# A change to a kernel

A Trainium2 kernel in raw Bass. Each change is traced through the code before it is run; then its result is given, and at the end why.

## The inputs

The reference program's inputs, by name, type and shape:

~~~text
L0_attn_hidden_states: float32 [8, 256, 256]
L0_attn_w_qkv: float32 [256, 768]
L0_attn_b_qkv: float32 [768]
L0_attn_w_proj: float32 [256, 256]
L0_attn_b_proj: float32 [256]
L0_ffn_router_w: float32 [256, 64]
L0_ffn_router_bias: float32 [64]
L0_ffn_wg: float32 [64, 256, 64]
L0_ffn_wu: float32 [64, 256, 64]
L0_ffn_wd: float32 [64, 64, 256]
L0_ffn_swg: float32 [2, 256, 256]
L0_ffn_swu: float32 [2, 256, 256]
L0_ffn_swd: float32 [2, 256, 256]
L1_attn_W_in: float32 [9248, 256]
L1_attn_conv_w: float32 [512, 1, 4]
L1_attn_conv_b: float32 [512]
L1_attn_A_log: float32 [32]
L1_attn_D_param: float32 [512]
L1_attn_dt_bias: float32 [32]
L1_attn_W_out: float32 [256, 512]
L1_ffn_W0: float32 [1024, 256]
L1_ffn_bias0: float32 [1024]
L1_ffn_W1: float32 [256, 1024]
L1_ffn_bias1: float32 [256]
~~~

## The kernel

This version passes the check below. Parts that the changes do not touch are left out, as marked.

~~~python
from contextlib import ExitStack
import concourse.bass as bass
from concourse import mybir
F32 = mybir.dt.float32
F32R = mybir.dt.float32r
BF16 = mybir.dt.bfloat16
F16 = mybir.dt.float16
ALU = mybir.AluOpType
ACT = mybir.ActivationFunctionType
AX = mybir.AxisListType
P = 128
D = 256
KD = D // P
B, S = 8, 256
NT = B * S // P
TOK = B * S
EPS = 1e-5
NH, HD = 16, 16
FE, TOPK = 64, 4
BIG = 3.0e38
SH, SHD, SN = 32, 16, 128
DI = SH * SHD
NC = DI // P
CHUNK = 512
NCH = TOK // CHUNK
TPC = CHUNK // P
# ... lines 27 to 33 left out
        self.bank, self.held, self.kept = 0, [[], []], 0
    def next_stage(self):
        self.bank = 1 - self.bank
        for sem in self.held[self.bank]:
# ... lines 38 to 43 left out
    def sem(self, name):
        self.count += 1
        held = self.held[self.bank]
        held.append(self.nc.alloc_semaphore(f"{name}_{self.count}", num=BANKS[self.bank][len(held)]))
        return held[-1]
# ... lines 49 to 52 left out
        def sb(name, shape, dt=F32):
            self.count += 1
            return ctx.enter_context(self.nc.sbuf_tensor(f"{name}_{self.count}", shape, dt))
# ... lines 56 to 73 left out
def flat(ap):
    return ap.rearrange("p a b -> p (a b)")
# ... lines 76 to 80 left out
STACK = SHIFT + PARTS
VW = 2 * HD
FRONT = NT // NCH
FSEQS = FRONT // 2
def stage_front(chip, x, xh, xl, ident, vpad, qk_dram, stack, consts, ins):
# ... lines 86 to 89 left out
    PARTBUFS = 3
    with ExitStack() as ctx:
        sb, pb = chip.memory(ctx)
# ... lines 93 to 106 left out
        turned = [pb(f"turned{n}", [P, KD, S]) for n in range(2)]
# ... lines 108 to 115 left out
        loaded, raw_loaded, split_done = chip.sem("loaded"), chip.sem("raw_loaded"), chip.sem("split_done")
# ... lines 117 to 127 left out
        with nc.Block() as block:
# ... lines 129 to 156 left out
            def _(pool):
# ... lines 158 to 167 left out
                def lowest(n):
                    _, mid, low = (parts[:, n % PARTBUFS, m, :] for m in split_order(n))
# ... lines 170 to 183 left out
            def _(pe):
# ... lines 185 to 194 left out
                def project(n):
                    c, blk = n // NB, n % NB
                    if n >= 3:
                        pe.wait_ge(qk_whole, n - 2)
                    if blk == 0:
                        pe.wait_ge(lo_ready, (c + 1) * FSEQS)
                    terms = [(w, a, k) for k in range(KD) for w, a in ((wh, xh), (wh, xl), (wl, xh))]
                    for m, (w, a, k) in enumerate(terms):
                        last = nc.tensor.matmul(pq[n % 3][:], w[:, k, blk * P:(blk + 1) * P],
                                                a[:, k, c * CHUNK:(c + 1) * CHUNK],
                                                start=(m == 0), stop=(m == len(terms) - 1))
                    last.then_inc(qk_done, 1)
# ... lines 207 to 262 left out
            def _(dve):
# ... lines 264 to 295 left out
                def keep(t):
# ... lines 297 to 302 left out
                    for odd in range(2):
                        at = odd * (VW + HD)
# ... lines 305 to 327 left out
HALF = NH // 2
# ... lines 329 to 331 left out
ROOM = 6
# ... lines 333 to 349 left out
def chunk_at(block, first):
    g, at = divmod(block - first, 4)
# ... lines 352 to 355 left out
        last = nc.vector.bn_aggr(moments[:, kind, i, :], norms["stats"][:, kind, i, :])
# ... lines 357 to 368 left out
def load_stack(sp, qk_dram, stack, in_loaded, u):
    seq, k = u // 2, u % 2
    for side in range(2):
        for run in RUNS:
            r, z, at = run[side]
# ... lines 374 to 376 left out
def stage_attention(chip, x, vpad, qk_dram, stack, consts, router, y, rows, norms, ident, blank, fill, xs_clear, ins):
# ... lines 378 to 381 left out
    with ExitStack() as ctx:
        sb, pb = chip.memory(ctx)
        wproj, bproj, identb, mask, reach = (consts[n] for n in ("wproj", "bproj", "identb", "causal_add", "reach"))
        ones = sb("ones", [P, 2, VW])
        masked = sb("masked", [P, 2, 3 * P])
# ... lines 387 to 398 left out
        loaded, in_loaded = consts["loaded"], consts["in_loaded"]
# ... lines 400 to 403 left out
        turned, exped, pv_done = chip.sem("turned"), chip.sem("exped"), chip.sem("pv_done")
# ... lines 405 to 420 left out
        with nc.Block() as block:
            @block.sync
            def _(sp):
# ... lines 424 to 440 left out
                for name in ("bias", "sums", "places"):
                    sp.dma_start(router[name][:], ins["router_" + name]).then_inc(router["loaded"], 16)
# ... lines 443 to 450 left out
                sp.wait_ge(router["loaded"], 3 * 16)
# ... lines 452 to 491 left out
            def _(pe):
                pe.wait_ge(loaded, 6 * 16)
                pe.wait_ge(ones_set, 2)
                def scores(n):
# ... lines 496 to 503 left out
                    nc.tensor.matmul(dst[:, P:3 * P], q[:, P:S], k, start=True, stop=True,
                                     skip_group_check=True).then_inc(scored, 1)
                def scores_turned(n):
# ... lines 507 to 514 left out
                    nc.tensor.matmul(dst[:, 0:P], identb[:], mask[:], start=False, stop=True,
                                     skip_group_check=True)
                    nc.tensor.matmul(dst[:, S:3 * P], k[:, P:S], q[:, P:S], start=True, stop=False,
                                     skip_group_check=True)
                    nc.tensor.matmul(dst[:, S:3 * P], identb[:], mask[:], start=False, stop=True,
                                     skip_group_check=True).then_inc(turned, 1)
                def values(u):
# ... lines 522 to 525 left out
                    for odd in range(2):
                        for m, (lo, col) in enumerate(((0, 0), (P, S))):
                            for side in range(2):
                                for g in range(QUADS):
                                    h = k * HALF + 2 * g + odd
                                    left_side = (vpad[:, 2 * seq + m, h * VW:(h + 1) * VW], ones[:, odd, :])[side]
                                    last = nc.tensor.matmul(
# ... lines 533 to 535 left out
                                        skip_group_check=True)
# ... lines 537 to 545 left out
                def project(seq):
                    pe.wait_ge(normed, 2 * seq + 2)
                    pe.wait_ge(shift_out, min(2 * seq + SECOND + 1, UNITS))
                    if seq:
                        pe.wait_ge(y_ready, seq)
                    for t in range(2):
                        for k in range(KD):
                            last = nc.tensor.matmul(misc[:, t * D:(t + 1) * D], oT[:, seq % 2, k, t * P:(t + 1) * P],
                                                    wproj[:, k, :], start=(k == 0), stop=(k == KD - 1),
                                                    skip_group_check=True)
                    last.then_inc(projected, 1)
# ... lines 557 to 571 left out
            def _(act):
                def hand_over(u):
# ... lines 574 to 576 left out
                    nc.scalar.activation(shift[:], misc[0:2 * HALF, 0:P], ACT.Copy, scale=-1.0).then_inc(shift_out, 1)
                def weigh(n):
                    act.wait_ge(turned, n + 1)
# ... lines 580 to 583 left out
                def high(r):
                    act.wait_ge(raw_loaded[r], 16)
                    src, dst, _ = raw_parts(r)
                    nc.scalar.activation(dst, src, ACT.Copy).then_inc(raw_high, 1)
# ... lines 588 to 607 left out
            def _(dve):
# ... lines 609 to 621 left out
                def invert(u, half):
# ... lines 623 to 626 left out
                    cols = slice(half * P, (half + 1) * P)
                    nc.vector.reciprocal(rinv[:, cols], po[u % 2][:, 1, cols]).then_inc(inverted, 1)
# ... lines 629 to 637 left out
                def low(r):
# ... lines 639 to 661 left out
                dve.wait_ge(loaded, 6 * 16)
# ... lines 663 to 718 left out
def stage_route(chip, x, rows, norms, xh, xl, y, ident, xs, t, ahead, router, ins):
    nc = chip.nc
    chip.next_stage()
    TB = 8
# ... lines 723 to 725 left out
    with ExitStack() as ctx:
        sb, pb = chip.memory(ctx)
# ... lines 728 to 745 left out
        before = sb("before", [P, PARTIES, NE])
# ... lines 747 to 758 left out
        turned = [acc[0][:], acc[1][:], pg[0][:].rearrange("p (k l) -> p k l", l=S)]
# ... lines 760 to 776 left out
        with nc.Block() as block:
# ... lines 778 to 808 left out
            def _(pe):
                def turn(g):
                    for b in (2 * g, 2 * g + 1):
                        if g >= EARLY_NORMS:
                            pe.wait_ge(xn_ready, b - 2 * EARLY_NORMS + 1)
                        if b >= len(turned):
                            pe.wait_ge(lo_ready, b - len(turned) + 1)
# ... lines 816 to 837 left out
                def rank(g):
                    n = g * TPC // TB
                    at = g * TPC % TB
                    last = nc.tensor.matmul(ps[n][:, at:at + TPC, :], sums[:, 0, :], chosen[:, tiles(g), :],
                                            start=(at == 0), stop=False, skip_group_check=True)
                    for j in range(g * TPC, (g + 1) * TPC):
                        to = j + 1 - n * TB
# ... lines 845 to 898 left out
                nc.tensor.matmul(pn[0:1, 2 * P:3 * P], own[:, 0:1], ident[:], start=True, stop=True,
                                 skip_group_check=True).then_inc(owner_turned, 1)
                down(NOW - 1, SHARED - 1)
            @block.scalar
            def _(act):
                def scaled(dst, src, kind, i):
                    return normal(nc, norms, dst, src, kind, i)
                def high_part(b):
                    act.wait_ge(xn_turned, b + 1)
                    nc.scalar.activation(xh[:, :, b * S:(b + 1) * S], turned[b % len(turned)],
                                         ACT.Copy).then_inc(hi_ready, 1)
# ... lines 910 to 935 left out
                for n in range(STEPS):
# ... lines 937 to 943 left out
                    nc.scalar.activation(hh[:, n % 2, :], prod[:, n % 2, :], ACT.Copy).then_inc(hi_done, 1)
                    if n == 1:
                        act.wait_ge(shifted, 1)
                        nc.scalar.activation(flat(expd[:]), flat(logit[:]), ACT.Exp).then_inc(exp_done, 1)
# ... lines 948 to 951 left out
            def _(dve):
# ... lines 953 to 1010 left out
                def find_slots(g):
                    n = g * TPC // TB
                    at = g * TPC % TB
# ... lines 1014 to 1103 left out
def stage_slots(chip, spare, ident, xs, ys, ahead, t, ins):
# ... lines 1105 to 1107 left out
    with ExitStack() as ctx:
        sb, pb = chip.memory(ctx)
# ... lines 1110 to 1117 left out
        py = [[pb(f"py{n}{k}", [P, QUAD, P]) for k in range(KD)] for n in range(2)]
# ... lines 1119 to 1121 left out
        turned = chip.sem("turned")
# ... lines 1123 to 1126 left out
        with nc.Block() as block:
# ... lines 1128 to 1139 left out
            def _(sp):
# ... lines 1141 to 1144 left out
                for i in range(NQ + 2):
                    if i + DEEP < NQ:
                        sp.wait_ge(turned, 2 * (i + 1))
# ... lines 1148 to 1158 left out
            def _(pe):
                def turn(g):
                    pe.wait_ge(x_loaded[g % DEEP], (g // DEEP + 1) * 16)
                    for h in range(2):
# ... lines 1163 to 1168 left out
                        last.then_inc(turned, 1)
# ... lines 1170 to 1210 left out
            def _(act):
                def copy(g):
                    act.wait_ge(turned, 2 * g + 1)
                    if g >= 2:
                        act.wait_ge(up_done, g - 1)
                    nc.scalar.activation(xT[:, g % 2, 0:2, :], pt[0][:], ACT.Copy).then_inc(copied[0], 1)
                copy(0)
                for g in range(NQ + 1):
# ... lines 1219 to 1225 left out
                    if g >= 1:
# ... lines 1227 to 1229 left out
                        nc.scalar.activation(yg[(g - 1) % 2][:, :, 0:P], py[(g - 1) % 2][0][:],
                                             ACT.Copy).then_inc(y_out[0], 1)
            @block.vector
            def _(dve):
                def copy(g):
                    dve.wait_ge(turned, 2 * g + 2)
# ... lines 1236 to 1239 left out
                for g in range(NQ + 1):
# ... lines 1241 to 1249 left out
                        last.then_inc(hid_done, 1)
                    if g >= 1:
                        dve.wait_ge(down_done, g)
                        if g >= 3:
# ... lines 1254 to 1259 stand in the diff
BACK = 2 * TPC
MID_KINDS = 2
def stage_mid(chip, x, y, xh, xl, ys, moe, t, ident, ins):
    nc = chip.nc
    chip.next_stage()
    slots, share = moe["slots"], moe["share"]
    val = t["val"].rearrange("p v (t n) -> p v t n", n=P)
    sh, sl, l_gate, prod, hh, hl = (t["late"][n] for n in ("sh", "sl", "gate", "prod", "hh", "hl"))
    with ExitStack() as ctx:
        sb, pb = chip.memory(ctx)
        back = sb("back", [P, BACK, TOPK, D])
        norms = {n: sb("norm_" + n, shape) for n, shape in (
            ("stats", [P, MID_KINDS, NT, 6]), ("moments", [P, MID_KINDS, NT, 2]), ("power", [P, TPC]),
            ("negmean", [P, MID_KINDS, NT]), ("var", [P, MID_KINDS, NT]), ("rstd", [P, MID_KINDS, NT]),
            ("shift", [P, MID_KINDS, NT]))}
        power, rstd, shift = norms["power"], norms["rstd"], norms["shift"]
# ... lines 1276 to 1282 stand in the diff
        pad = sb("pad", [P, NC, CHUNK // S, TAPS - 1 + S])
        conv = sb("conv", [P, NC, CHUNK // S, S])
        valT = sb("valT", [P, 2, CHUNK])
        gate = sb("gate", [P, 2, CHUNK])
# ... lines 1287 to 1289 left out
        ld_tok = sb("ld_tok", [P, NT, SH])
        turned = [pb(f"turned{n}", [P, KD, S]) for n in range(2)]
# ... lines 1292 to 1294 left out
        pcum = pin[0][:].rearrange("p (t h) -> p t h", h=SH)
        prest = pin[1][:, 0:B * SH].rearrange("p (b h) -> p b h", h=SH)
        pcT = [flat(bank[:])[0:SH, :] for bank in (turned[0], turned[1], pt, turned[0])]
# ... lines 1298 to 1306 left out
        loaded, raw_loaded, split_done = chip.sem("loaded"), chip.sem("raw_loaded"), chip.sem("split_done")
        padded, proj_done, taken = chip.sem("padded"), chip.sem("proj_done"), chip.sem("taken")
# ... lines 1309 to 1329 left out
        with nc.Block() as block:
            @block.sync
            def _(sp):
                sp.dma_start(wraw[:], ins["w_in"]).then_inc(raw_loaded, 16)
                for dst, src in ((tri, "tri"), (chan, "chan"), (dt_bias, "dt_bias"), (rate, "rate_log")):
                    sp.dma_start(dst[:], ins[src]).then_inc(loaded, 16)
# ... lines 1336 to 1354 left out
            def _(pool):
# ... lines 1356 to 1376 left out
                nc.gpsimd.memset(pad[:, :, :, 0:TAPS - 1], 0.0).then_inc(padded, 1)
# ... lines 1378 to 1393 left out
            def _(pe):
# ... lines 1395 to 1404 left out
                def project(c, some):
                    pe.wait_ge(lo_ready, c * 2 + 2)
                    for n in some:
                        blk = order(c)[n]
                        if n < 3:
                            after(pe, taken, c * CB_IN)
                        else:
                            pe.wait_ge(taken, c * CB_IN + (n - 2))
                        for m, (w, a, k) in enumerate(parts):
                            last = nc.tensor.matmul(pin[n % 3][:], w[:, k, blk * P:(blk + 1) * P],
                                                    a[:, k, bass.ts(c, CHUNK)],
                                                    start=(m == 0), stop=(m == len(parts) - 1))
                        last.then_inc(proj_done, 1)
# ... lines 1418 to 1480 left out
                project(LAST, range(3, CB_IN))
                pe.wait_ge(ld_done, 1)
                for c in range(LAST):
                    cumulate(c)
# ... lines 1485 to 1491 stand in the diff
            @block.scalar
            def _(act):
                def normal_rows(g):
                    act.wait_ge(shift_ready, MID_KINDS * g + OF_X + 1)
# ... lines 1496 to 1504 left out
                def high_part(g):
                    for b in range(2 * g, 2 * g + 2):
                        act.wait_ge(xn_turned, b + 1)
                        nc.scalar.activation(xh[:, :, b * S:(b + 1) * S], turned[b % 2][:],
                                             ACT.Copy).then_inc(hi_ready, 1)
# ... lines 1510 to 1540 left out
                def values(c, v):
                    act.wait_ge(val_turned, c * NC + v + 1)
                    nc.scalar.activation(val[:, v, c * TPC:(c + 1) * TPC, :],
                                         pv[v % 2][:].rearrange("p (t n) -> p t n", n=P), ACT.Copy).then_inc(val_out, 1)
                def split(s):
                    act.wait_ge(s_loaded, SHARED * 16)
                    nc.scalar.activation(sh[:, s, :], sraw[s], ACT.Copy).then_inc(s_half, 1)
                def late_step(n):
# ... lines 1549 to 1555 left out
                    nc.scalar.activation(hh[:], prod[:], ACT.Copy).then_inc(l_hi_done, 1)
# ... lines 1557 to 1569 left out
                act.wait_ge(loaded, CONSTS * 16)
                act.wait_ge(padded, 1)
# ... lines 1572 to 1593 left out
                nc.scalar.activation(flat(soft[:]), flat(soft[:]), ACT.Ln, bias=1.0).then_inc(soft_done, 1)
# ... lines 1595 to 1605 left out
            def _(dve):
# ... lines 1607 to 1668 left out
                nc.vector.tensor_copy(flat(wh[:]), flat(wraw[:])).then_inc(split_done, 1)
# ... lines 1670 to 1673 left out
                dve.wait_ge(loaded, CONSTS * 16)
# ... lines 1675 to 1704 left out
                for c in range(NCH):
                    dve.wait_ge(sums_done, c + 1)
                    nc.vector.tensor_copy(cum[:, c * CHUNK:(c + 1) * CHUNK], pcT[c]).then_inc(cum_out, 1)
# ... lines 1708 to 1712 left out
        sb, _ = chip.memory(outer)
# ... lines 1714 to 1719 left out
            "val": sb("val", [P, NC, TOK]),
# ... lines 1721 to 1746 left out
GROUPS = 4
PER = 2 * GROUPS
ORDER = [2 * g + odd for odd in range(2) for g in range(GROUPS)]
BLK_STEPS = NCH * PER
# ... lines 1751 to 1757 stand in the diff
def project_out(nc, bank, z, wout, b):
    rows = bank[:].rearrange("p (i d) -> p i d", d=D)
    for i in range(2):
        for blk in range(NC):
# ... lines 1762 to 1764 left out
def stage_ssm_heads(chip, x, xh, xl, y, t, shared, ins):
# ... lines 1766 to 1768 left out
    val = t["val"].rearrange("p v (t n) -> p v t n", n=P)
    out = t["val"]
    padded = y.rearrange("p t d -> p (t d)").rearrange("p (h t n) -> p h t n", h=PER, n=2 * SHD)
    WCOL = 2 * KD * P
    with ExitStack() as ctx:
# ... lines 1774 to 1782 stand in the diff
        decay = sb("decay", [P, 2, CHUNK])
        grown = sb("grown", [P, 2, BPC, P])
        cS = sb("cS", [P, KEEP, BPC, P])
        mixT = sb("mixT", [P, KEEP, CHUNK])
# ... lines 1787 to 1789 left out
        pick = sb("pick", [P, 2, 2 * SHD])
        none = sb("none", [P, 1])
        early = x.rearrange("p t d -> p (t d)").rearrange("p (h c) -> p h c", c=KD * P)
        pbT, pcT = shared["banks"][1], shared["banks"][2]
        pcb = [pb(f"pcb{n}", [P, CHUNK]) for n in range(2)]
        py = [pb(f"py{n}", [P, CHUNK]) for n in range(2)]
        pstate = pb("pstate", [P, B * SHD])
        psum = pcb + py
        loaded = chip.sem("loaded")
        w_loaded = [chip.sem("w_loaded") for _ in range(2)]
        cum_loaded = [chip.sem("cum_loaded") for _ in range(CUMS)]
        gate_loaded = [chip.sem("gate_loaded") for _ in range(2)]
        w_half, w_split = chip.sem("w_half"), chip.sem("w_split")
        b_done, c_done = chip.sem("b_done"), chip.sem("c_done")
        b_out, c_out, dec_masked, dec_out = (chip.sem(n) for n in ("b_out", "c_out", "dec_masked", "dec_out"))
        grown_out, c_scaled = chip.sem("grown_out"), chip.sem("c_scaled")
        cb_done, mix_out = chip.sem("cb_done"), chip.sem("mix_out")
        y_done, z_half, z_out = chip.sem("y_done"), chip.sem("z_half"), chip.sem("z_out")
        v_ready, none_set, zeros_set = chip.sem("v_ready"), chip.sem("none_set"), chip.sem("zeros_set")
# ... lines 1809 to 1815 stand in the diff
            return early[:, head, :] if head < EARLY else late[:, head - EARLY, :]
        def states_at(n):
            if n < PER:
                return n
            b, j = (n + NEXT_W) // BLK_STEPS, (n + NEXT_W) % BLK_STEPS
            return b * PER + j if 0 < b < NC and j < PER else None
        with nc.Block() as block:
            @block.sync
            def _(sp):
                def weights(i):
# ... lines 1826 to 1829 left out
                    sp.dma_start(wraw[:, i % 2, :], ins["w_bc"][b * PER + ORDER[j], :, :]
                                 ).then_inc(w_loaded[i % 2], 16)
                def streams(m):
                    b, c = m // NCH, m % NCH
                    if m >= 2:
                        sp.wait_ge(z_out, m - 1)
                    cols = slice(c * CHUNK, (c + 1) * CHUNK)
                    sp.dma_start(gate[:, m % 2, :], t["gate"][b, :, cols]).then_inc(gate_loaded[m % 2], 16)
# ... lines 1838 to 1844 stand in the diff
                    if n >= CUMS:
                        sp.wait_ge(dec_masked, n - CUMS + 1)
                        sp.wait_ge(grown_out, n - CUMS + 1)
                    row = t["cum"][b * PER + ORDER[j]:b * PER + ORDER[j] + 1, c * CHUNK:(c + 1) * CHUNK]
                    sp.dma_start(cumrow[:, n % CUMS, :], row.broadcast_to([P, CHUNK])
                                 ).then_inc(cum_loaded[n % CUMS], 16)
                    if n >= CUMS and states_at(n - CUMS + 2) is not None:
                        weights(states_at(n - CUMS + 2))
                    if j == 2:
                        streams(n // PER)
                    if n == EARLY // PER * BLK_STEPS + PER:
                        sp.wait_ge(y_done, EARLY // PER * NCH * 2)
# ... lines 1857 to 1862 left out
                sp.wait_ge(c_done, HEAD_STEPS)
# ... lines 1864 to 1868 left out
            def _(pool):
# ... lines 1870 to 1873 left out
                for odd in range(2):
                    nc.gpsimd.memset(pick[:, odd, odd * SHD:(odd + 1) * SHD], 1.0).then_inc(pick_set, 1)
                def split(b, j):
                    i = b * PER + j
                    pool.wait_ge(w_loaded[i % 2], (i // 2 + 1) * 16)
                    if b:
                        pool.wait_ge(c_done, (b - 1) * BLK_STEPS + (NCH - 1) * PER + j + 1)
                    nc.gpsimd.tensor_tensor(wh[:, j, :], wraw[:, i % 2, :], none[:].broadcast_to([P, WCOL]),
                                            ALU.add).then_inc(w_half, 1)
                    pool.wait_ge(w_half, i + 1)
                    nc.gpsimd.tensor_tensor(wl[:, j, :], wraw[:, i % 2, :], wh[:, j, :].bitcast(F32),
                                            ALU.subtract).then_inc(w_split, 1)
# ... lines 1886 to 1893 stand in the diff
                nc.gpsimd.memset(padded, 0.0).then_inc(zeros_set, 1)
                for j in range(2, GROUPS):
                    split(0, j)
                pool.wait_ge(zeros_set, 1)
                for j in range(GROUPS):
                    values(0, j)
                for j in range(GROUPS, PER):
# ... lines 1901 to 1911 left out
            def _(pe):
                def total(q, k):
                    n = q * KD + k
                    pe.wait_ge(decayed, q + 1)
                    if n >= len(psum):
                        pe.wait_ge(sums_out[k], (n - len(psum)) // KD + 1)
                    nc.tensor.matmul(psum[n % len(psum)][:], y[:, 2 * q, k * P:(k + 1) * P],
                                     mixT[:, q % KEEP, :], start=True, stop=True).then_inc(summed, 1)
                def states(i):
                    b, j = i // PER, i % PER
                    pe.wait_ge(w_loaded[i % 2], (i // 2 + 1) * 16)
                    if i == 0:
                        for k in range(KD):
                            pe.wait_ge(sums_out[k], B)
# ... lines 1926 to 1932 left out
                def project(bank, n, what, done):
                    _, c, j = place(n)
                    parts = [(w, a, k) for k in range(KD) for w, a in ((wh, xh), (wh, xl), (wl, xh))]
                    for m, (w, a, k) in enumerate(parts):
                        col = (what * KD + k) * P
                        last = nc.tensor.matmul(bank[:], w[:, j, col:col + P], a[:, k, c * CHUNK:(c + 1) * CHUNK],
                                                start=(m == 0), stop=(m == len(parts) - 1))
                    last.then_inc(done, 1)
                def products(n):
                    pe.wait_ge(b_out, n + 1)
# ... lines 1943 to 1959 stand in the diff
                    bank = py[chunk % 2]
                    for i in range(TPC):
                        for g in range(GROUPS):
                            last = nc.tensor.matmul(
                                bank[g * 32:(g + 1) * 32, i * P:(i + 1) * P],
                                padded[:, odd * GROUPS + g, c * TPC + i, :],
                                mixT[:, (n - GROUPS + 1 + g) % KEEP, i * P:(i + 1) * P],
                                start=(not odd and i == 0), stop=(odd == 1), skip_group_check=True)
                    for q in range(BPC):
                        at = (c * BPC + q) * 2 * SHD
                        for g in range(GROUPS):
                            head = b * PER + ORDER[odd * GROUPS + g]
                            last = nc.tensor.matmul(
                                bank[g * 32:(g + 1) * 32, q * S + P:(q + 1) * S],
                                sums(head)[:, at:at + 2 * SHD], cS[:, (n - GROUPS + 1 + g) % KEEP, q, :],
                                start=False, stop=(odd == 1), skip_group_check=True)
                    last.then_inc(y_done, 1)
# ... lines 1977 to 1983 stand in the diff
                            states(states_at(n))
                        if c == 0:
                            pe.wait_ge(w_split, b * PER + j + 1)
# ... lines 1987 to 2005 stand in the diff
            def _(act):
                nc.scalar.activation(flat(rest[:]), flat(rest[:]), ACT.Exp).then_inc(rest_out, 1)
                def decays(n):
                    b, c, j = place(n)
                    head = b * PER + ORDER[j]
# ... lines 2011 to 2019 left out
                    act.wait_ge(cum_loaded[n % CUMS], (n // CUMS + 1) * 16)
                    row = cumrow[:, n % CUMS, :].rearrange("p (q l) -> p q l", l=S)
                    nc.scalar.activation(grown[:, n % 2, :, :], row[:, :, P:S], ACT.Exp).then_inc(grown_out, 1)
                for q in range(B):
                    n = q * KD
                    act.wait_ge(summed, n + 1)
                    at = slice(q * SHD, (q + 1) * SHD)
                    src = psum[n % len(psum)][:].rearrange("p (h d) -> p h d", d=SHD)
# ... lines 2028 to 2038 stand in the diff
                    if q >= KEEP:
                        dve.wait_ge(summed, (q - KEEP + 1) * KD)
                    dst = mixT[:, q % KEEP, :].rearrange("p (v h d) -> p v h d", v=NC, d=SHD)
                    src = val[:, :, 2 * q, :].rearrange("p v (h d) -> p v h d", d=SHD)
                    by = rest[:, q, :].rearrange("p (v h) -> p v h", v=NC)
                    nc.vector.tensor_tensor(dst, src, by.unsqueeze(3).broadcast_to([P, NC, PER, SHD]),
                                            ALU.mult).then_inc(decayed, 1)
                def keep_sums(q):
                    n = q * KD + 1
                    dve.wait_ge(summed, n + 1)
                    at = slice(P + q * SHD, P + (q + 1) * SHD)
                    src = psum[n % len(psum)][:].rearrange("p (h d) -> p h d", d=SHD)
                    nc.vector.tensor_copy(early[:, :, at], src[:, 0:EARLY, :])
                    nc.vector.tensor_copy(late[:, :, at], src[:, EARLY:SH, :]).then_inc(sums_out[1], 1)
                def keep_states(i):
# ... lines 2054 to 2056 left out
                    nc.vector.tensor_tensor(
                        sums(head).rearrange("p (q z d) -> p q z d", z=2, d=SHD),
                        pstate[:].rearrange("p (q d) -> p q d", d=SHD).unsqueeze(2).broadcast_to([P, B, 2, SHD]),
                        pick[:, head % 2, :].rearrange("p (z d) -> p z d", d=SHD).unsqueeze(1)
                        .broadcast_to([P, B, 2, SHD]), ALU.mult).then_inc(state_out, 1)
                def mask_row(n):
# ... lines 2063 to 2071 stand in the diff
                    dve.wait_ge(dec_out, n + 1)
                    if n >= KEEP:
                        dve.wait_ge(y_done, (n - KEEP) // GROUPS + 1)
                    nc.vector.tensor_tensor(mixT[:, n % KEEP, :], pcb[n % 2][:], decay[:, n % 2, :], ALU.mult
                                            ).then_inc(mix_out, 1)
                def scale_c(n):
                    dve.wait_ge(grown_out, n + 1)
                    dve.wait_ge(c_out, n + 1)
                    if n >= KEEP:
                        dve.wait_ge(y_done, (n - KEEP) // GROUPS + 1)
# ... lines 2082 to 2084 left out
                def take(m):
                    b, c = m // NCH, m % NCH
                    cols = slice(c * CHUNK, (c + 1) * CHUNK)
# ... lines 2088 to 2092 left out
                    nc.vector.tensor_tensor(out[:, b, cols], direct[:, m % 2, :], gate[:, m % 2, :],
                                            ALU.mult).then_inc(z_out, 1)
                dve.wait_ge(rest_out, 1)
                for q in range(2):
                    decayed_values(q)
                for q in range(B):
# ... lines 2099 to 2104 stand in the diff
                for n in range(HEAD_STEPS):
                    if n + 1 < HEAD_STEPS:
# ... lines 2107 to 2121 stand in the diff
LN_Y, LN_X, LN_END = range(BACK_KINDS)
def stage_back(chip, t, x, y, xh, ident, shared, ins):
    nc = chip.nc
    chip.next_stage()
    zT = t["val"]
# ... lines 2127 to 2129 left out
    with ExitStack() as ctx:
        sb, pb = chip.memory(ctx)
# ... lines 2132 to 2146 left out
        turned = [pb(f"turned{n}", [P, KD, S]) for n in range(2)]
# ... lines 2148 to 2150 left out
        loaded = chip.sem("loaded")
# ... lines 2152 to 2171 left out
        with nc.Block() as block:
            @block.sync
            def _(sp):
                sp.dma_start(bias0[:], ins["ffn_b0"]).then_inc(loaded, 16)
                sp.dma_start(bias1[:], ins["ffn_b1"]).then_inc(loaded, 16)
# ... lines 2177 to 2191 left out
            def _(pe):
                def project(b):
                    pe.wait_ge(y_in, b - JOINT + 1 if b < 2 * JOINT - 1 else b - JOINT + 2)
                    project_out(nc, bank_of(b), zT, wout, b).then_inc(projected, 1)
# ... lines 2196 to 2244 left out
            def _(act):
                def take(b):
                    act.wait_ge(projected, b + 1)
                    nc.scalar.activation(flat(y[:, 2 * b:2 * b + 2, :]), bank_of(b)[:], ACT.Copy).then_inc(y_in, 1)
# ... lines 2249 to 2256 left out
                def normal(b):
# ... lines 2258 to 2263 left out
                    nc.scalar.activation(xn[:, b % 2, :, :], xn16[:, b % 2, :, :], ACT.Copy).then_inc(xn_ready, 1)
                def high_part(b):
                    act.wait_ge(xn_turned, b + 1)
                    nc.scalar.activation(xh[:, :, b * S:(b + 1) * S], turned[b % 2][:], ACT.Copy).then_inc(hi_ready, 1)
# ... lines 2268 to 2276 left out
                for n in range(NFH):
                    act.wait_ge(raw_loaded[n // (NFH // 2)], 16)
                    nc.scalar.activation(wh[:, n, :], wraw[:, n, :], ACT.Copy).then_inc(w_high, 1)
# ... lines 2280 to 2289 left out
                act.wait_ge(loaded, 32)
# ... lines 2291 to 2305 left out
            def _(dve):
# ... lines 2307 to 2351 left out
                dve.wait_ge(loaded, 32)
# ... lines 2353 to 2368 left out
def program(nc, io):
    with ExitStack() as mem:
        chip = Chip(nc)
# ... lines 2372 to 2377 left out
        sb, _ = chip.memory(mem)
# ... lines 2379 to 2383 left out
        def fill(sp, blank, part):
            rows = xs.rearrange("(a p n) d -> a p (n d)", p=P, n=BLANK)
            sp.dma_start(rows[part, :, :], flat(blank[:])).then_inc(xs_clear, 16)
        with ExitStack() as att:
            sb, _ = chip.memory(att)
            vpad = sb("vpad", [P, NT, NH * VW])
            stack = sb("stack", [STACK, ROOM, 2, HALF, S], BF16)
            consts = {
# ... lines 2392 to 2395 left out
                "reach": sb("reach", [P, 2 * P]),
                "in_loaded": [chip.kept_sem("in_loaded") for _ in range(ROOM)],
                "loaded": chip.kept_sem("att_loaded"),
# ... lines 2399 to 2416 left out
            router["loaded"] = chip.kept_sem("router_loaded")
# ... lines 2418 to 2428 left out
        sb, _ = chip.memory(mem)
# ... lines 2430 to 2439 left out
def layouts(a):
# ... lines 2441 to 2446 left out
    cols = np.arange(2 * D).reshape(2 * KD, P // HD, HD).transpose(0, 2, 1).reshape(-1)
    cols = np.concatenate([cols, np.arange(2 * D, 3 * D)])
# ... lines 2449 to 2462 left out
    low = np.tril(np.ones((P, P), bool))
# ... lines 2464 to 2469 left out
    cols = []
# ... lines 2471 to 2483 left out
    out["router_places"] = np.concatenate([bcast(first), bcast(NE * P - P - first), np.arange(P, dtype=np.float32)[:, None]],
                                   axis=1)
    w_in = a["L1_attn_W_in"].T
    nbc = SH * SN
    edge = np.zeros((D, CB_IN * P), np.float32)
    edge[:, :2 * DI] = w_in[:, :2 * DI]
    edge[:, 2 * DI:2 * DI + SH] = w_in[:, 2 * DI + 2 * nbc:]
    out["w_in"] = edge.reshape(KD, P, CB_IN * P).transpose(1, 0, 2)
    bc = w_in[:, 2 * DI:2 * DI + 2 * nbc].reshape(KD, P, 2, SH, SN)
    out["w_bc"] = bc.transpose(3, 1, 2, 0, 4).reshape(SH, P, 2 * KD * P)
    chan = np.concatenate([a["L1_attn_conv_w"].reshape(DI, TAPS), a["L1_attn_conv_b"].reshape(DI, 1)], axis=1)
# ... lines 2495 to 2503 stand in the diff
    w1 = a["L1_ffn_W1"].T.reshape(NFH, P, D).transpose(1, 0, 2)
    out["ffn_w"] = np.concatenate([w0, w1], axis=2)
    out["ffn_b0"] = a["L1_ffn_bias0"].reshape(NFH, P).T
    out["ffn_b1"] = bcast(a["L1_ffn_bias1"])
    return {k: np.ascontiguousarray(v) for k, v in out.items()}
# ... lines 2509 to 2523 left out
~~~

## The check

Each version is built for the chip and then run in the instruction-level simulator with its race detector on. The run must end, and the outputs must be finite and agree with the reference within bounds. A version can fail by a data race, a semaphore race, a deadlock, NaN or inf, wrong values, a read of memory that it has not written, or a refusal by the build. The simulator fills memory that was never written with NaN and refuses most reads of bytes that still belong to an earlier tile.

## Change 1, to the kernel above

~~~diff
--- before.py
+++ after.py
@@ -1254,6 +1254,8 @@
                             dve.wait_ge(y_stored[(g - 1) % 2], (g - 1) // 2 * 16)
                         nc.vector.tensor_copy(yg[(g - 1) % 2][:, :, P:D], py[(g - 1) % 2][1][:]).then_inc(y_out[1], 1)
 TAPS = 4
+KEYS = 4
+KEY = P // KEYS
 CB_IN = 2 * NC + 1
 BLOCKS = [b for v in range(NC) for b in (v, NC + v)] + [2 * NC]
 LAST_BLOCKS = [2 * NC] + list(range(2 * NC))
@@ -1276,7 +1278,7 @@
         wraw = sb("wraw", [P, KD, CB_IN * P])
         wh = sb("wh", [P, KD, CB_IN * P], F32R)
         wl = sb("wl", [P, KD, CB_IN * P], F32R)
-        tri = sb("tri", [P, 2, P])
+        tri = sb("tri", [P, 3, P])
         chan = sb("chan", [P, NC, TAPS + 1])
         dt_bias = sb("dt_bias", [SH, 1])
         rate = sb("rate", [P, SH])
@@ -1485,7 +1487,9 @@
                 values(LAST, (0, 1))
                 cumulate(LAST)
                 pe.wait_ge(taken, NCH * CB_IN)
-                nc.tensor.matmul(pcum, tri[:, 0, :], ld_tok[:], start=True, stop=True)
+                for odd in range(2):
+                    nc.tensor.matmul(pcum[:, odd:NT:2, :], tri[:, 2 * odd, :], ld_tok[:, odd:NT:2, :], start=True,
+                                     stop=True)
                 nc.tensor.matmul(prest, tri[:, 1, :], ld_tok[:, 0:NT:2, :], start=True,
                                  stop=True).then_inc(sums_done, 1)
                 values(LAST, (2, 3))
@@ -1751,7 +1755,8 @@
 HEAD_STEPS = NC * BLK_STEPS
 BPC = CHUNK // S
 KEEP = GROUPS + 2
-CUMS = 5
+CUMS = 4
+B_BUFS = 3
 EARLY = SH // 2
 NEXT_W = PER - 2
 JOINT = 3
@@ -1774,9 +1779,9 @@
         sb, pb = chip.memory(ctx)
         wraw, wh = shared["w_in"], shared["w_high"]
         wl = sb("wl", [P, PER, WCOL], F32R)
-        mask = sb("mask", [P, P])
+        mask = sb("mask", [P, 2, P])
         skip = sb("skip", [P, NC])
-        bT = sb("bT", [P, 2, CHUNK])
+        bT = sb("bT", [P, B_BUFS, CHUNK])
         cT = sb("cT", [P, 2, CHUNK])
         cumrow = sb("cumrow", [P, CUMS, CHUNK])
         masked = sb("masked", [P, 2, CHUNK])
@@ -1809,7 +1814,7 @@
         rest_out, decayed, summed = chip.sem("rest_out"), chip.sem("decayed"), chip.sem("summed")
         sums_out = [chip.sem("sums_out") for _ in range(KD)]
         state_done, state_out, x_loaded = chip.sem("state_done"), chip.sem("state_out"), chip.sem("x_loaded")
-        pick_set = chip.sem("pick_set")
+        pick_set, cleared, v_even = chip.sem("pick_set"), chip.sem("cleared"), chip.sem("v_even")
         def place(n):
             return n // BLK_STEPS, n // PER % NCH, n % PER
         def sums(head):
@@ -1838,7 +1843,7 @@
                     sp.dma_start(direct[:, m % 2, :], t["valT"][b, :, cols]).then_inc(gate_loaded[m % 2], 16)
                 for i in range(2):
                     weights(i)
-                sp.dma_start(mask[:], ins["mask_turned"][:, 0:P]).then_inc(loaded, 16)
+                sp.dma_start(mask[:], ins["mask_turned"]).then_inc(loaded, 16)
                 sp.dma_start(skip[:], ins["skip"]).then_inc(loaded, 16)
                 for n in range(HEAD_STEPS):
                     b, c, j = place(n)
@@ -1886,8 +1891,15 @@
                 def values(b, j):
                     h = ORDER[j]
                     at = h % 2 * SHD
-                    nc.gpsimd.tensor_copy(padded[:, j, :, at:at + SHD], val[:, b, :, h * SHD:(h + 1) * SHD]
-                                          ).then_inc(v_ready, 1)
+                    cols = slice(h * SHD, (h + 1) * SHD)
+                    nc.gpsimd.tensor_copy(padded[:, j, 0:NT:2, at:at + SHD], val[:, b, 0:NT:2, cols]
+                                          ).then_inc(v_even, 1)
+                    pool.wait_ge(v_even, b * PER + j + 1)
+                    for g in range(KEYS):
+                        to = slice(P - (g + 1) * KEY, P - g * KEY)
+                        nc.gpsimd.tensor_copy(padded[to, j, 1:NT:2, at:at + SHD],
+                                              val[g * KEY:(g + 1) * KEY, b, 1:NT:2, cols]).then_inc(v_ready, 1)
+                    pool.wait_ge(v_ready, (b * PER + j + 1) * KEYS)
                 for j in range(2):
                     split(0, j)
                 pool.wait_ge(summed, KD * B)
@@ -1943,17 +1955,23 @@
                     pe.wait_ge(c_out, n + 1)
                     if n >= 2:
                         pe.wait_ge(mix_out, n - 1)
+                    if n == 0:
+                        pe.wait_ge(cleared, 2)
                     for i in range(TPC):
-                        o = slice(i * P, (i + 1) * P)
-                        last = nc.tensor.matmul(pcb[n % 2][:, o], bT[:, n % 2, o], cT[:, n % 2, o],
-                                                start=True, stop=True)
+                        for g in range(KEYS):
+                            at = (KEYS - 1 - g if i % 2 else g) * KEY
+                            keys = slice(i * P + g * KEY, i * P + (g + 1) * KEY)
+                            reach = slice(keys.start, (i + 1) * P)
+                            last = nc.tensor.matmul(pcb[n % 2][at:at + KEY, reach], bT[:, n % B_BUFS, keys],
+                                                    cT[:, n % 2, reach], start=True, stop=True,
+                                                    skip_group_check=True)
                     last.then_inc(cb_done, 1)
                 def outputs(n):
                     b, c, j = place(n)
                     chunk, odd = n // PER, j // GROUPS
                     pe.wait_ge(mix_out, n + 1)
                     pe.wait_ge(c_scaled, n + 1)
-                    pe.wait_ge(v_ready, b * PER + j + 1)
+                    pe.wait_ge(v_ready, (b * PER + j + 1) * KEYS)
                     pe.wait_ge(state_out, b * PER + j + 1)
                     if not odd and chunk >= 2:
                         pe.wait_ge(z_out, chunk - 1)
@@ -1977,7 +1995,7 @@
                 for q in range(B):
                     for k in range(KD):
                         total(q, k)
-                for n in range(HEAD_STEPS + 2):
+                for n in range(HEAD_STEPS + GROUPS - 1):
                     if n < HEAD_STEPS:
                         b, c, j = place(n)
                         if states_at(n) is not None:
@@ -1987,19 +2005,21 @@
                         if n >= 1:
                             pe.wait_ge(b_out, n)
                         project(pbT, n, 0, b_done)
-                        if n >= 1:
-                            pe.wait_ge(c_out, n)
-                        project(pcT, n, 1, c_done)
                     if n == HEAD_STEPS:
                         pe.wait_ge(shared["out_loaded"], 16)
                         pe.wait_ge(z_out, (NC - 1) * NCH + 1)
                         project_out(nc, shared["banks"][0], out, shared["w_out"], 0).then_inc(shared["projected"], 1)
-                    if 1 <= n <= HEAD_STEPS:
+                    if n % GROUPS == 2 and n >= GROUPS:
+                        outputs(n - GROUPS + 1)
+                    if n % 2 == 0 and 2 <= n <= HEAD_STEPS:
+                        products(n - 2)
                         products(n - 1)
+                    if n < HEAD_STEPS:
+                        if n >= 1:
+                            pe.wait_ge(c_out, n)
+                        project(pcT, n, 1, c_done)
                     if n == HEAD_STEPS + 1:
                         project_out(nc, pbT, out, shared["w_out"], 1).then_inc(shared["projected"], 1)
-                    if n >= 2 and (n - 2) % GROUPS == GROUPS - 1:
-                        outputs(n - 2)
                 pe.wait_ge(z_out, (NC - 1) * NCH + 2)
                 project_out(nc, pcT, out, shared["w_out"], 2).then_inc(shared["projected"], 1)
             @block.scalar
@@ -2028,11 +2048,11 @@
                     nc.scalar.activation(early[:, :, at], src[:, 0:EARLY, :], ACT.Copy)
                     nc.scalar.activation(late[:, :, at], src[:, EARLY:SH, :], ACT.Copy).then_inc(sums_out[0], 1)
                 for n in range(HEAD_STEPS):
+                    act.wait_ge(b_done, n + 1)
+                    if n >= B_BUFS:
+                        act.wait_ge(cb_done, n - B_BUFS + 1)
+                    nc.scalar.activation(bT[:, n % B_BUFS, :], pbT[:], ACT.Copy).then_inc(b_out, 1)
                     decays(n)
-                    act.wait_ge(b_done, n + 1)
-                    if n >= 2:
-                        act.wait_ge(cb_done, n - 1)
-                    nc.scalar.activation(bT[:, n % 2, :], pbT[:], ACT.Copy).then_inc(b_out, 1)
             @block.vector
             def _(dve):
                 def decayed_values(q):
@@ -2063,9 +2083,9 @@
                     dve.wait_ge(cum_loaded[n % CUMS], (n // CUMS + 1) * 16)
                     if n >= 2:
                         dve.wait_ge(dec_out, n - 1)
-                    nc.vector.tensor_tensor(masked[:, n % 2, :].rearrange("p (i l) -> p i l", l=P),
-                                            cumrow[:, n % CUMS, :].rearrange("p (i l) -> p i l", l=P),
-                                            mask[:].unsqueeze(1).broadcast_to([P, TPC, P]), ALU.add
+                    nc.vector.tensor_tensor(masked[:, n % 2, :].rearrange("p (q l) -> p q l", l=S),
+                                            cumrow[:, n % CUMS, :].rearrange("p (q l) -> p q l", l=S),
+                                            flat(mask[:]).unsqueeze(1).broadcast_to([P, BPC, S]), ALU.add
                                             ).then_inc(dec_masked, 1)
                 def mix(n):
                     dve.wait_ge(cb_done, n + 1)
@@ -2099,6 +2119,10 @@
                     if q + 2 < B:
                         decayed_values(q + 2)
                     keep_sums(q)
+                for k in range(KD):
+                    dve.wait_ge(sums_out[k], B)
+                for bank in pcb:
+                    nc.vector.memset(bank[:], 0.0).then_inc(cleared, 1)
                 dve.wait_ge(loaded, 32)
                 dve.wait_ge(pick_set, 2)
                 mask_row(0)
@@ -2107,15 +2131,17 @@
                         mask_row(n + 1)
                     if states_at(n) is not None:
                         keep_states(states_at(n))
+                    if n % 2 == 0 and n:
+                        mix(n - 2)
+                        mix(n - 1)
                     dve.wait_ge(c_done, n + 1)
                     if n >= 2:
                         dve.wait_ge(cb_done, n - 1)
                     nc.vector.tensor_copy(cT[:, n % 2, :], pcT[:]).then_inc(c_out, 1)
-                    if n >= 1:
-                        mix(n - 1)
                     scale_c(n)
                     if n >= PER + 2 and (n - 2) % PER == 0:
                         take((n - 2) // PER - 1)
+                mix(HEAD_STEPS - 2)
                 mix(HEAD_STEPS - 1)
                 take(HEAD_STEPS // PER - 1)
 BACK_KINDS = 3
@@ -2495,9 +2521,10 @@
     out["chan"] = chan.reshape(NC, P, TAPS + 1).transpose(1, 0, 2)
     out["dt_bias"] = a["L1_attn_dt_bias"].reshape(SH, 1)
     out["rate_log"] = bcast(a["L1_attn_A_log"])
-    out["tri"] = np.stack([low.T, low & ~np.eye(P, dtype=bool)], axis=1).astype(np.float32)
+    turned = np.arange(P).reshape(KEYS, KEY)[::-1].reshape(-1)
+    out["tri"] = np.stack([low.T, low & ~np.eye(P, dtype=bool), low.T[:, turned]], axis=1).astype(np.float32)
     masked = np.where(low.T, 0.0, -BIG)
-    out["mask_turned"] = np.concatenate([masked, np.zeros((P, P))], axis=1).astype(np.float32)
+    out["mask_turned"] = np.stack([masked, masked[turned, :]], axis=1).astype(np.float32)
     out["skip"] = a["L1_attn_D_param"].reshape(NC, P).T
     out["w_out"] = a["L1_attn_W_out"].T.reshape(NC, P, D).transpose(1, 0, 2)
     w0 = a["L1_ffn_W0"].T.reshape(KD, P, NFH, P).transpose(1, 2, 0, 3).reshape(P, NFH, D)
~~~

### Trace

1. The diff in order.
- Constants `KEYS = 4`, `KEY = 32`; `tri` grows to `[P, 3, P]`; the `pcum` matmul splits into even and odd tiles in bank `pin[0]`.
- `CUMS` 5 to 4 (`cumrow`, `cum_loaded`), `B_BUFS = 3` (`bT`), `mask` becomes `[P, 2, P]`; new semaphores `cleared`, `v_even`.
- `values` makes five Pool copies, with odd tiles in reversed 32-row groups; `v_ready` counts four per head.
- `products` makes 16 matmuls on 32-partition strips of `pcb`, over query columns from the key group on.
- The PE, ACT and DVE loops are reordered: products and mixes go in pairs, `outputs` one step later, the `bT` copy before `decays`; DVE clears `pcb`.
- `layouts` changes `tri` and `mask_turned`.

2. Key order. `turned` is [96..127, 64..95, 32..63, 0..31]. `tri[:, 2]` is `low.T[:, turned]`, so row m of `pcum` for an odd tile is the cumulative sum at key `turned[m]`. `masked[turned, :]` puts key `turned[p]` on row p. In `products`, odd i and g = 0 gives `at = 96` for keys 0..31, which agrees. In `values`, g = 0 writes `padded[96:128]` from `val[0:32]`, which agrees. Tile parity is that of `c * TPC + i` with TPC = 4, hence that of i. `flat(mask[:])` is 256 wide, even then odd, broadcast over BPC = 2, matching 512 columns. The readers of `pcum` and the bias in `decays` are left out; the printed uses need only key order.

3. Two starts in `pin[0]`. Does the second `start=True` harm the first half? The Trainium skill's PSUM page says the flag clears bits of the bank, not data. Each half has one matmul with `stop=True` and nothing accumulates afterwards; columns are disjoint, 8 x 32 each. `sums_done` sits on the later `prest` matmul, and the TensorE page says matmuls complete in order. Closed.

4. Unwritten parts of `pcb`. For group g, columns before g * 32 of each tile are not written. Could `mix` read stale sums there, or NaN? `total` used these banks through `psum = pcb + py`. DVE now waits `sums_out[k]` to B = 8 for both k, so ACT's and its own reads, and the PE writes they awaited, are over. It then clears both banks, each adding one to `cleared`. PE waits `cleared` 2 in `products(0)`, before any product. Even/odd placement depends on i only, so the same regions stay zero for every n, and the mask makes their decay 0: 0 x 0. Start flags clear bits only, so the zeros survive.

5. Operands. `bT[:, buf, keys]` is a 128 x 32 stationary, and the output starts at 0/32/64/96, a legal column tile. Different column tiles may write one bank, and all rows form one row tile. `outputs` already writes `bank[g * 32:(g + 1) * 32]` with 32-column F32 weights. Pool touches only SBUF in `values`; its copy shifts partitions by multiples of 32. The skill says each core serves its own 16 partitions for ordinary compute; it does not say what a shifted copy does, so this stays a small risk. The input `val` was completed before the stage; the `padded` clear is awaited by `pool.wait_ge(zeros_set, 1)`. The four copies write disjoint rows, and Pool waits for each group's completion.

6. `v_ready`. `outputs(3)` waits 16, the four heads times four; `outputs(127)` waits 32 * 4 = 128, the final count. For b >= 1 the callers of `values` are left out, but order by head is the order the former count also needed. `take` overwrites `val` block b only after odd outputs, whose wait covers all eight heads.

7. First trips of the loop (HEAD_STEPS = 128). PE 0: B0, C0. PE 1: B1 after `b_out` 1, C1 after `c_out` 1. PE 2: B2, products 0 and 1 (need `b_out` 2, `c_out` 2, both from trip 1), C2. DVE 2: `mask_row(3)`, mix 0 and 1, then the C2 copy, which waits `cb_done` 1. PE 4: products 2 and 3 need `mix_out` 1 and 2, from DVE 2. PE 6: `outputs(3)` needs `mix_out` 4 (DVE 4) and `c_scaled` 4 (DVE 3).

8. Middle trip n = 10. PE: B10; `outputs(7)` (mix 7 at DVE 8); products 8 and 9; C10. DVE 10: mix 8 and 9 need `y_done` 1; `scale_c(10)` needs `y_done` (10-6)//4+1 = 2, from `outputs(7)`, already ahead of C10 on PE. `take(0)` follows at DVE 10, after both outputs of chunk 0. `outputs(19)` needs `z_out` 1, which this take supplies. Mix 10 at DVE 12 needs `y_done` 2. No cycle.

9. ACT. Trip n copies `bT` after `cb_done` n-2, i.e. products(n-3), freeing slot n % 3. For even n these products are in PE n-2, for odd n in PE n-1. `decays` follows the copy; its left-out wait for the two-deep `decay` would naturally be mix(n-2). For even n that mix is in DVE n, fed by PE n, which needs only `b_out` n from ACT n-1. DVE n's own `mask_row(n+1)` needs `dec_out` n, i.e. `decays(n-1)`, which needs mix(n-3), done at DVE n-2. It closes.

10. `CUMS = 4`. Row n waits `dec_masked` and `grown_out` n-3. The first weights call in the loop is at n = 4 for `states_at(2)`, so weight 2 is not skipped. `states(m)` at PE m needs SP m+2, which needs `decays(m-2)`; for m = 4 that may need mix 0, at DVE 2, with rows 0..3 loaded. At n = 72 SP waits `y_done` 16, from `outputs(63)` at PE 66; that needs no row past 72. The Pool lines that order later splits against `values` are left out. `outputs(27)` moves from PE 29 to 30, so a Pool that put `values(1, 0)` before `split(1, 2)` would stick, since `states(12)` opens PE 30; no printed line shows that order.

11. Last trips. PE 126: `outputs(123)`. PE 128: `z_out` 13 comes from `take(12)` at DVE 106; then products 126 and 127, with `c_out` 128 and `b_out` 128. So `pbT` is free for `project_out` at 129, and `pcT` later. DVE after the loop: mix 126 and 127 need `y_done` 31, given at PE 126. PE 130 is the last index of `range(131)`: `outputs(127)` needs `mix_out` 128. `take(15)` then has `y_done` 32.

12. Space and semaphores. In the heads stage `bT` adds 2 KiB, `mask` 512 B, and `cumrow` drops 2 KiB: net 512 B. `tri` adds 512 B. The totals cannot be formed. Semaphores change by one net, to 38 printed; the size of `BANKS` is left out.

13. Weighing. No fault follows from the printed lines. The riskiest access is the `mix` read of never-multiplied `pcb` corners, closed by the `cleared` memsets and `pe.wait_ge(cleared, 2)`. What remains is the unseen Pool order, the unseen semaphore limit and the shifted Pool copies. The forecast is that it passes.

Verdict before the run: it passes the check (chance of passing: 80 in 100).

### Result

The version passed the check. It also gave the right result on a Trainium2 chip.

## Why change 1 passed

A near version failed with a data race:

~~~text
RaceCondition: Serialization hazard (Pool instruction with Q7 core 6 writing SBUF partitions 96-111 then Pool instruction with Q7 core 0 writing SBUF partitions 96-111): the earlier instruction is Pool instruction #349 and engine Pool is only synchronized with Pool instructions through #347 when the current instruction issues; two Q7 cores both reading, or both writing, the same 16 SBUF partitions at the same time can corrupt data and hang the Pool engine (seen on trn2 hardware). Make the Pool engine wait for the earlier instruction's completion before it issues the current one.
Earlier instruction:
[cut]
~~~

From that version to this one:

~~~diff
--- before.py
+++ after.py
@@ -1815,5 +1815,5 @@
         sums_out = [chip.sem("sums_out") for _ in range(KD)]
         state_done, state_out, x_loaded = chip.sem("state_done"), chip.sem("state_out"), chip.sem("x_loaded")
-        pick_set, cleared = chip.sem("pick_set"), chip.sem("cleared")
+        pick_set, cleared, v_even = chip.sem("pick_set"), chip.sem("cleared"), chip.sem("v_even")
         def place(n):
             return n // BLK_STEPS, n // PER % NCH, n % PER
@@ -1893,10 +1893,12 @@
                     at = h % 2 * SHD
                     cols = slice(h * SHD, (h + 1) * SHD)
-                    nc.gpsimd.tensor_copy(padded[:, j, 0:NT:2, at:at + SHD], val[:, b, 0:NT:2, cols])
+                    nc.gpsimd.tensor_copy(padded[:, j, 0:NT:2, at:at + SHD], val[:, b, 0:NT:2, cols]
+                                          ).then_inc(v_even, 1)
+                    pool.wait_ge(v_even, b * PER + j + 1)
                     for g in range(KEYS):
                         to = slice(P - (g + 1) * KEY, P - g * KEY)
-                        last = nc.gpsimd.tensor_copy(padded[to, j, 1:NT:2, at:at + SHD],
-                                                     val[g * KEY:(g + 1) * KEY, b, 1:NT:2, cols])
-                    last.then_inc(v_ready, 1)
+                        nc.gpsimd.tensor_copy(padded[to, j, 1:NT:2, at:at + SHD],
+                                              val[g * KEY:(g + 1) * KEY, b, 1:NT:2, cols]).then_inc(v_ready, 1)
+                    pool.wait_ge(v_ready, (b * PER + j + 1) * KEYS)
                 for j in range(2):
                     split(0, j)
@@ -1970,5 +1972,5 @@
                     pe.wait_ge(mix_out, n + 1)
                     pe.wait_ge(c_scaled, n + 1)
-                    pe.wait_ge(v_ready, b * PER + j + 1)
+                    pe.wait_ge(v_ready, (b * PER + j + 1) * KEYS)
                     pe.wait_ge(state_out, b * PER + j + 1)
                     if not odd and chunk >= 2:
~~~

The place that could most easily break is the Pool `values`. Its five copies now include four that shift partitions: group g reads `val[g * KEY:(g + 1) * KEY]` and writes `padded[to]`, with `to` equal to 96..127 for g = 0 and 0..31 for g = 3.

The message counts Q7 cores from the operand's start. The even copy starts at 0, so core 6 writes 96..111. The g = 0 copy writes from 96, so its core 0 writes 96..111 too. That matches the message, so the pair is likely the even copy and the first shifted one. Different columns do not help: the rule, from the message, is about two cores on the same 16 partitions.

The near version had no Pool wait between these copies. Here `.then_inc(v_even, 1)` with `pool.wait_ge(v_even, b * PER + j + 1)` finishes the even copy first. `pool.wait_ge(v_ready, (b * PER + j + 1) * KEYS)` finishes the four shifted ones before the next head's even copy. Among themselves the four write disjoint rows and read disjoint rows. PE's wait is scaled by `KEYS` to match four increments per head.

The new zero corners of `pcb` are covered by the two memsets and `pe.wait_ge(cleared, 2)`.

The trace in hindsight. Step 5 came nearest, noting that "Pool waits for each group's completion", but it did not name the hazard of two cores on the same partitions that the waits prevent.

Its words "Pool waits for each group's completion" are false if a group is one shifted copy: there is one wait after the even copy and one after all four shifted copies.

Step 12's "38 printed" holds: the printed `chip.sem` calls of the heads stage make 37 semaphores before the change, and the change adds one net (`cleared` and `v_even` in, one `cum_loaded` out).

Step 9 guessed at the left-out wait in `decays`; steps 10 and 12 rested on the unseen Pool order and `BANKS`. The pass settles those doubts, and the chip run gave the right result with the shifted copies.

To carry over. When Pool copies start at different partitions, count the Q7 cores from each operand's start and check for a Pool completion wait between instructions in which different cores write, or read, the same 16 partitions. When one increment per head becomes several, check that every waiter's count is scaled.
